# Macaron block: feed-forward, grouped causal attention, feed-forward, over eight entries

A Trainium2 kernel in raw Bass, and a series of changes to it. Each change is traced through the code, then its result is given.

The kernel runs a feed-forward layer, causal grouped attention and a second feed-forward layer on eight entries of 512 tokens. Its work is cut into stages `F`, `S`, `P` and `B`, and one `Step` works on up to four entries at once, each in a different stage; `TIMELINE` fixes the sequence of pieces, and every engine block walks it and issues its share of each piece. The tensor engine writes four `work` banks, three `st_ps` banks and `mix` in PSUM, the scalar and vector engines drain them, GpSimd does element-wise work in SBUF, and the sync engine issues the DMAs. All ordering between engines comes from counting semaphores: `filled` and `drained` per work bank, and one per kind of result, with wait values that `st.work` and `st.upto` compute from the number of entries finished before the step. Each layer norm has its own `bn`, `mv`, `rstd`, `xn`, `hi` and `lo` buffers, which are reused at every step.

## The inputs

The reference program's inputs, by name, type and shape:

~~~text
L0_attn_x: float32 [8, 512, 128]
L0_attn_Wq: float32 [128, 128]
L0_attn_bq: float32 [128]
L0_attn_Wk: float32 [128, 32]
L0_attn_bk: float32 [32]
L0_attn_Wv: float32 [128, 32]
L0_attn_bv: float32 [32]
L0_attn_ln_g: float32 [128]
L0_attn_ln_b: float32 [128]
L0_attn_Wo: float32 [128, 128]
L0_attn_bo: float32 [128]
L0_ffn_w_gate: int32 [384, 128]
L0_ffn_w_up: int32 [384, 128]
L0_ffn_w_down: int32 [128, 384]
~~~

## The kernel

This version passes the check below.

~~~python
from contextlib import ExitStack
import numpy as np
import concourse.bass as bass
from concourse import mybir
F32 = mybir.dt.float32
F16 = mybir.dt.float16
BF16 = mybir.dt.bfloat16
I32 = mybir.dt.int32
ALU = mybir.AluOpType
ACT = mybir.ActivationFunctionType
AX = mybir.AxisListType
P = 128
ENTRIES, TOKENS, D = 8, 512, 128
TILES = TOKENS // P
G, H, HD = 4, 4, 8
KB = 32
BLOCKS = TOKENS // KB
CHUNKS = 3
HIDDEN = CHUNKS * P
EPS = 1e-5
WSCALE = 2.0 ** -7
QSCALE = float(HD) ** -0.5
TANH_SCALE = 0.5 * 128.0 / 127.0
FFN_SCALE = 0.25 * (128.0 / 127.0) ** 3
MASKED = -1e30
PROBS_RING = 8
ADDED = 9
PACK = {}
_at = 0
for _name, _n in (("wqkv", G * P + 2 * P), ("wo", D), ("ln_b", P), ("bo", D),
                  ("bq", G), ("bk", 1), ("bv", 1), ("ln_g", 1), ("ident", P), ("mask_s", P), ("mask_t", P),
                  ("eye", KB), ("block", H * HD), ("low_q", 1), ("low_k", 1), ("neg_half", TILES), ("eps", TILES), ("minus_one", TILES), ("zero", 1)):
    PACK[_name] = (_at, _at + _n)
    _at += _n
PACKED = _at
SCORE_TILES = [(t, tuple(range(h, h + n))) for t in range(BLOCKS)
               for n in ((4 if t < 4 else 2 if t < 8 else 1),) for h in range(0, H, n)]
FIRST_HALF = sum(t < BLOCKS // 2 for t, _ in SCORE_TILES)
def spread(stage, pieces, start, end, cost=None):
    cost = cost or [1] * len(pieces)
    total, at, placed = sum(cost), 0, []
    for piece, c in zip(pieces, cost):
        placed.append((start + (end - start) * at / total, (stage,) + piece))
        at += c
    return placed
def timeline():
    placed = spread("S", [("keys", 0)] + [("queries", g) for g in range(G)] + [("values", 0)], *AT_PROJECTIONS)
    scores = spread("S", [("scores", s) for s in range(len(SCORE_TILES))], *AT_SCORES,
                    [KB * (t + 1) * len(heads) + 130 for t, heads in SCORE_TILES])
    placed += scores
    placed += [(scores[FIRST_HALF][0] - 1e-6, ("S", "maxima", 0)), (AT_SCORES[1], ("S", "maxima", 1))]
    probs = spread("P", [("probs", u) for u in range(BLOCKS)], *AT_PROBS,
                   [TOKENS - KB * u + 60 for u in range(BLOCKS)])
    placed += probs
    places = [at for at, _ in probs] + [AT_PROBS[1]] * 2
    placed += [(places[u + 1] + 1e-6, ("P", "mix", u)) for u in range(BLOCKS)]
    placed += [(at, ("B",) + piece) for at, piece in AT_BACK]
    placed += [(at, ("F",) + piece) for at, piece in AT_FRONT]
    return [item for _, item in sorted(placed, key=lambda x: x[0])]
AT_PROJECTIONS = (0.0, 0.07)
AT_SCORES = (0.11, 0.97)
AT_PROBS = (0.03, 0.95)
AT_BACK = [(0.04, ("sums", 0)), (0.10, ("turn_out", 0)), (0.14, ("stats", "inner")), (0.21, ("norm", "inner")),
           (0.24, ("turn", "inner")), (0.30, ("out_proj", 0)), (0.34, ("stats", "ln3")), (0.41, ("norm", "ln3")),
           (0.45, ("turn", "ln3")), (0.52, ("hidden", 0)), (0.55, ("gated", 0)), (0.59, ("parts", 0)),
           (0.60, ("hidden", 1)), (0.63, ("gated", 1)), (0.67, ("parts", 1)),
           (0.68, ("hidden", 2)), (0.71, ("gated", 2)), (0.75, ("parts", 2)), (0.85, ("down", 0))]
AT_FRONT = [(0.01, ("stats", "ln1")), (0.08, ("norm", "ln1")), (0.12, ("turn", "ln1")),
            (0.17, ("hidden", 0)), (0.20, ("gated", 0)), (0.25, ("parts", 0)),
            (0.26, ("hidden", 1)), (0.29, ("gated", 1)), (0.35, ("parts", 1)),
            (0.36, ("hidden", 2)), (0.39, ("gated", 2)), (0.44, ("parts", 2)), (0.55, ("down", 0)), (0.60, ("carry", 0)),
            (0.61, ("stats", "ln2")), (0.70, ("norm", "ln2")), (0.80, ("turn", "ln2"))]
def work_uses(item):
    stage, what, k = item
    n = {"keys": 1, "queries": 1, "values": 1, "scores": 1, "sums": 1, "turn_out": 2, "turn": 1,
         "hidden": 2, "down": 1, "out_proj": 1}.get(what, 0)
    return [(stage, what, k, j) for j in range(n)]
SCORE_BANKS, OTHER_BANKS = 2, 2
WORK = SCORE_BANKS + OTHER_BANKS
ST_BANKS = 3
STAGES = "FSPB"
NORM_ON_SCALAR = ("ln1", "ln2", "inner", "ln3")
TIMELINE = timeline()
USES = [u for item in TIMELINE for u in work_uses(item)]
SLOT = {u: i % SCORE_BANKS for i, u in enumerate(u for u in USES if u[1] == "scores")}
SLOT.update({u: SCORE_BANKS + i % OTHER_BANKS for i, u in enumerate(u for u in USES if u[1] != "scores")})
PER = {s: {stage: sum(1 for u in USES if SLOT[u] == s and u[0] == stage) for stage in STAGES}
       for s in range(WORK)}
UNITS = [(u, g, n) for u in range(BLOCKS) for n in (1 if TOKENS - KB * u > 256 else 2 if TOKENS - KB * u >= 128 else 4,)
         for g in range(0, G, n)]
assert len(UNITS) % ST_BANKS == 0
UNITS_UPTO = [sum(1 for v, _, _ in UNITS if v <= u) for u in range(BLOCKS)]
class Step:
    LEAD = {"F": 2, "S": 1, "P": 0, "B": -1}
    def __init__(self, b, parity):
        self.b, self.parity = b, parity
        self.before = {stage: b + lead for stage, lead in self.LEAD.items()}
        self.stages = STAGES
        if isinstance(b, int):
            self.stages = [stage for stage in STAGES if 0 <= self.before[stage] < ENTRIES]
            self.before = {stage: min(max(n, 0), ENTRIES) for stage, n in self.before.items()}
    def items(self):
        return [i for i in TIMELINE if i[0] in self.stages]
    def upto(self, stage, per, k):
        return self.before[stage] * per + k
    def work(self, use):
        s = SLOT[use]
        rank = sum(1 for u in USES[:USES.index(use) + 1] if SLOT[u] == s and u[0] in self.stages)
        return self.work_before(s) + rank
    def work_before(self, slot):
        if isinstance(self.b, int):
            return sum(n * PER[slot][stage] for stage, n in self.before.items())
        return self.b * sum(PER[slot].values()) + sum(PER[slot][stage] * lead for stage, lead in self.LEAD.items())
def wait_for(eng, sem, value):
    if not isinstance(value, int) or value > 0:
        eng.wait_ge(sem, value)
def macaron(nc, x, packed, wgu, wd, out):
    x_v = x.rearrange("e (i p) d -> e p i d", p=P)
    out_v = out.rearrange("e (i p) d -> e p i d", p=P)
    with ExitStack() as ctx:
        def sb(name, shape, dt=F32):
            return ctx.enter_context(nc.sbuf_tensor(name, [P] + shape, dt))
        def sem(name):
            return ctx.enter_context(nc.semaphore(name))
        params = sb("params", [PACKED])
        def par(name):
            a, z = PACK[name]
            return params[:, a:z]
        wgu_i = sb("wgu_i", [2 * HIDDEN], I32)
        wd_i = sb("wd_i", [HIDDEN], I32)
        wgu_s = sb("wgu_s", [2 * HIDDEN], F16)
        wd_s = sb("wd_s", [HIDDEN], F16)
        NQKV = G * P + 2 * P
        w_hi = sb("w_hi", [NQKV], F16)
        w_lo = sb("w_lo", [NQKV], F16)
        wo_g = sb("wo_g", [D])
        wo_hi = sb("wo_hi", [D], F16)
        wo_lo = sb("wo_lo", [D], F16)
        bo_all = sb("bo_all", [D])
        bq_s = sb("bq_s", [G])
        mask_s = sb("mask_s_b", [P], BF16)
        mask_t = sb("mask_t_b", [P], BF16)
        eye = sb("eye_b", [KB], BF16)
        ident = par("ident")
        WK, WV = G * P, G * P + P
        x_in = sb("x_in", [TILES, D])
        x_front = sb("x_front", [TILES, D])
        x_mid = sb("x_mid", [ENTRIES, TILES, D])
        x_att = sb("x_att", [TILES, D])
        y = sb("y", [TILES, D])
        ln = {}
        for name in ("ln1", "ln2", "inner", "ln3"):
            ln[name] = dict(
                bn=sb(f"{name}_bn", [TILES, 6]), mv=sb(f"{name}_mv", [TILES, 2]), rstd=sb(f"{name}_rstd", [TILES]),
                var=sb(f"{name}_var", [TILES]), s_var=sem(f"{name}_var_eps"),
                minus=sb(f"{name}_minus_rstd", [TILES]), s_minus=sem(f"{name}_minus_rstd_ready"),
                shift=sb(f"{name}_shift", [TILES]), s_shift=sem(f"{name}_shift_ready"),
                xn=sb(f"{name}_xn", [TILES, D]), hi=sb(f"{name}_hi", [TOKENS], F16), lo=sb(f"{name}_lo", [TOKENS], F16),
                s_bn=sem(f"{name}_tile_stats"), s_mv=sem(f"{name}_moments"), s_rstd=sem(f"{name}_rstd_ready"),
                s_xn=sem(f"{name}_normalised"), s_hi=sem(f"{name}_high_part"))
        gate = sb("gate", [1])
        attended = sb("attended", [TILES, D])
        ln["ln1"]["src"], ln["ln2"]["src"], ln["inner"]["src"], ln["ln3"]["src"] = x_in, x_front, attended, x_att
        ffn = {}
        for st in "FB":
            ffn[st] = dict(
                th=sb(f"{st}_th", [2, TOKENS]), a=sb(f"{st}_a", [2, TOKENS]), h=sb(f"{st}_h", [CHUNKS, TOKENS]),
                hi=sb(f"{st}_hhi", [CHUNKS, TOKENS], F16), lo=sb(f"{st}_hlo", [CHUNKS, TOKENS], F16),
                s_th=sem(f"{st}_tanh_ready"), s_hi=sem(f"{st}_hidden_high"), s_lo=sem(f"{st}_hidden_low"))
        q_hi = sb("q_hi", [2, TOKENS], F16)
        q_f = sb("q_f", [2, TOKENS])
        q_rows = sb("q_rows", [2, BLOCKS, G, KB], F16)
        k_rows = sb("k_rows", [TOKENS], F16)
        k_diag = sb("k_diag", [2, BLOCKS, H, KB], F16)
        v_turned = sb("v_turned", [TOKENS])
        v_diag = sb("v_diag", [2, BLOCKS, H * HD])
        m_all = sb("m_all", [2, H, 8])
        m_parts = sb("m_parts", [2, 2, KB], F16)
        m_turned = sb("m_turned", [2, 2, KB], F16)
        probs = sb("probs", [PROBS_RING, G, TOKENS])
        prob_sum = sb("prob_sum", [G, TOKENS])
        num_t = sb("num_t", [TOKENS])
        den_t = sb("den_t", [TOKENS])
        rden = sb("rden", [TILES * G * H])
        work = ctx.enter_context(nc.psum_tensor("work", [P, WORK, 512], F32))
        mix = ctx.enter_context(nc.psum_tensor("mix", [P, 512], F32))
        st_ps = ctx.enter_context(nc.psum_tensor("st_ps", [P, ST_BANKS, 512], F32))
        def bank(use):
            return work[:, SLOT[use], :]
        params_loaded, ints_loaded, x_loaded, y_free = sem("params_loaded"), sem("ints_loaded"), sem("x_loaded"), sem("y_free")
        weights_ready, wo_scaled, w_high, bias_product = sem("weights_ready"), sem("wo_scaled"), sem("w_high"), sem("bias_product")
        k_cleared = sem("k_diag_cleared")
        filled = [sem(f"work{s}_filled") for s in range(WORK)]
        drained = [sem(f"work{s}_drained") for s in range(WORK)]
        q_high, q_done, k_done, k_placed = sem("q_high"), sem("q_rows_ready"), sem("k_rows_ready"), sem("k_diag_ready")
        v_done = sem("v_diag_ready")
        m_high, m_split, m_turn, m_in_rows = sem("m_high"), sem("m_split"), sem("m_turned_ready"), sem("m_in_q_rows")
        st_filled, exp_done, mix_done, sum_done = sem("st_filled"), sem("exp_done"), sem("mix_done"), sem("prob_sum_done")
        num_out = sem("num_out")
        x_mid_done = sem("x_mid_done")
        SETUP = 9
        block = ctx.enter_context(nc.Block())
        def run(eng, piece):
            for b in range(-2, 1):
                step(eng, piece, Step(b, b % 2))
            with eng.Fori(1, 4, 2) as b:
                step(eng, piece, Step(b, 1))
                step(eng, piece, Step(b + 1, 0))
            for b in range(5, ENTRIES + 1):
                step(eng, piece, Step(b, b % 2))
        def st_tile(st, e, n, w):
            return st_ps[:, e % ST_BANKS, 0:n * w].rearrange("p (j w) -> p j w", w=w)
        def step(eng, piece, st):
            for item in st.items():
                piece(st, *item)
        def wait_drained(eng, st, use):
            eng.wait_ge(drained[SLOT[use]], st.work(use))
        def wait_filled(eng, st, use):
            eng.wait_ge(filled[SLOT[use]], st.work(use))
        @block.sync
        def _(sp):
            sp.dma_start(x_in[:, :, :], x_v[0]).then_inc(x_loaded, 16)
            sp.dma_start(params[:, :], packed).then_inc(params_loaded, 16)
            sp.dma_start(wgu_i[:, :], wgu).then_inc(ints_loaded, 16)
            sp.dma_start(wd_i[:, :], wd).then_inc(ints_loaded, 16)
            def piece(st, stage, what, k):
                if (stage, what) == ("F", "down") and (not isinstance(st.b, int) or st.b + 3 < ENTRIES):
                    wait_drained(sp, st, (stage, what, k, 0))
                    sp.dma_start(x_in[:, :, :], x_v[bass.ds(st.b + 3, 1)].rearrange("a p i d -> p (a i) d")
                                 ).then_inc(x_loaded, 16)
                if what == "maxima":
                    sp.wait_ge(m_turn, st.upto("S", 2, k + 1))
                    for g in range(G):
                        for part in range(2):
                            row = 3 * HD + part
                            sp.dma_start(
                                q_rows[row:row + 3 * KB + 1:KB, 1 - st.parity, 8 * k:8 * k + 8, g, :],
                                m_turned[KB * g:KB * g + KB, k, part, :]).then_inc(m_in_rows, 16)
                if (stage, what) == ("B", "down"):
                    wait_drained(sp, st, (stage, what, k, 0))
                    sp.dma_start(out_v[bass.ds(st.b - 1, 1)].rearrange("a p i d -> p (a i) d"), y[:, :, :]
                                 ).then_inc(y_free, 16)
            run(sp, piece)
            sp.wait_ge(y_free, 16 + 16 * ENTRIES)
        @block.tensor
        def _(pe):
            mm = nc.tensor.matmul
            pe.wait_ge(params_loaded, 16)
            mm(mix[:, 0:D], par("ln_b"), par("wo"), start=True, stop=True).then_inc(bias_product, 1)
            pe.wait_ge(weights_ready, SETUP)
            pe.wait_ge(k_cleared, 1)
            def begin(st, use):
                wait_for(pe, drained[SLOT[use]], st.work(use) - 1)
                return bank(use)
            def turn_tiles(st, use, src):
                ps = begin(st, use)
                for i in range(TILES):
                    last = nc.tensor.transpose(ps[:, P * i:P * i + P], src[:, P * i:P * i + P], ident)
                last.then_inc(filled[SLOT[use]], 1)
            def three_passes(ps, w_a, w_b, x_a, x_b, start):
                mm(ps, w_a, x_a, start=start, stop=False, skip_group_check=True)
                mm(ps, w_a, x_b, start=False, stop=False, skip_group_check=True)
                return mm(ps, w_b, x_a, start=False, stop=True, skip_group_check=True)
            def piece(st, stage, what, k):
                uses = work_uses((stage, what, k))
                if what in ("keys", "queries", "values"):
                    x2 = ln["ln2"]
                    a = {"keys": WK, "queries": P * k, "values": WV}[what]
                    if what == "keys":
                        s = SLOT[("F", "turn", "ln2", 0)]
                        pe.wait_ge(drained[s], st.work_before(s))
                    ps = begin(st, uses[0])
                    three_passes(ps, w_hi[:, a:a + P], w_lo[:, a:a + P], x2["hi"][:, :], x2["lo"][:, :], True
                                 ).then_inc(filled[SLOT[uses[0]]], 1)
                elif what == "scores":
                    t, heads = SCORE_TILES[k]
                    n = KB * (t + 1)
                    if k == 0:
                        pe.wait_ge(q_done, st.upto("S", G, G))
                        pe.wait_ge(k_placed, st.upto("S", 1, 1))
                    ps = begin(st, uses[0])
                    for j, h in enumerate(heads):
                        mm(ps[:, n * j:n * j + n], q_rows[:, 1 - st.parity, t, :, :], k_diag[:, 1 - st.parity, 0:t + 1, h, :],
                           start=(j == 0), stop=False, skip_group_check=True)
                    diag = ps[:, 0:n * len(heads)].rearrange("p (j n) -> p j n", n=n)[:, :, n - KB:n]
                    mm(diag, mask_s[:, :], eye[:, :].unsqueeze(1).to_broadcast([P, len(heads), KB]),
                       start=False, stop=True, skip_group_check=True).then_inc(filled[SLOT[uses[0]]], 1)
                elif what == "probs":
                    if k == 0:
                        pe.wait_ge(m_in_rows, st.upto("P", 2 * 2 * G * 16, 2 * 2 * G * 16))
                    w = TOKENS - KB * k
                    for e, (u, g, n) in enumerate(UNITS):
                        if u != k:
                            continue
                        wait_for(pe, exp_done, st.upto("P", len(UNITS), e + 1 - ST_BANKS))
                        o = st_tile(st, e, n, w)
                        for j in range(n):
                            mm(o[:, j, :], k_diag[:, st.parity, u, :, :], q_rows[:, st.parity, u:BLOCKS, g + j, :],
                               start=(j == 0), stop=False, skip_group_check=True)
                        mm(o[:, :, 0:KB], mask_t[:, :], eye[:, :].unsqueeze(1).to_broadcast([P, n, KB]),
                           start=False, stop=True, skip_group_check=True).then_inc(st_filled, 1)
                elif what == "mix":
                    w = TOKENS - KB * k
                    pe.wait_ge(exp_done, st.upto("P", len(UNITS), UNITS_UPTO[k]))
                    if k == 0:
                        pe.wait_ge(v_done, st.upto("P", 1, 1))
                        wait_for(pe, num_out, st.upto("P", 1, 0))
                    for g in range(G):
                        last = mm(mix[KB * g:KB * g + KB, KB * k:TOKENS], v_diag[:, st.parity, k, :], probs[:, k % PROBS_RING, g, 0:w],
                                  start=(k == 0), stop=(k == BLOCKS - 1), skip_group_check=True)
                    last.then_inc(mix_done, 1)
                elif what == "sums":
                    pe.wait_ge(sum_done, st.upto("B", ADDED, ADDED))
                    ps = begin(st, uses[0])
                    for g in range(G):
                        mm(ps[KB * g:KB * g + KB, :], par("block"), prob_sum[:, g, :], start=True, stop=False,
                           skip_group_check=True)
                    for u in range(ADDED, BLOCKS):
                        for g in range(G):
                            last = mm(ps[KB * g:KB * g + KB, KB * u:TOKENS], par("block"),
                                      probs[:, u % PROBS_RING, g, 0:TOKENS - KB * u], start=False, stop=(u == BLOCKS - 1),
                                      skip_group_check=True)
                    last.then_inc(filled[SLOT[uses[0]]], 1)
                elif what == "turn_out":
                    pe.wait_ge(num_out, st.upto("B", 1, 1))
                    turn_tiles(st, uses[0], num_t)
                    wait_drained(pe, st, ("B", "sums", 0, 0))
                    turn_tiles(st, uses[1], den_t)
                elif what == "turn":
                    L = ln[k]
                    pe.wait_ge(L["s_xn"], st.upto(stage, 1, 1))
                    turn_tiles(st, uses[0], L["xn"][:, :, :].rearrange("p i d -> p (i d)"))
                elif what == "hidden":
                    L, F = ln["ln1" if stage == "F" else "ln3"], ffn[stage]
                    if k == 0:
                        wait_low(st, "ln1" if stage == "F" else "ln3")
                    for j in range(2):
                        ps = begin(st, uses[j])
                        w = wgu_s[:, HIDDEN * j + P * k:HIDDEN * j + P * k + P]
                        mm(ps, w, L["hi"][:, :], start=True, stop=False)
                        mm(ps, w, L["lo"][:, :], start=False, stop=True).then_inc(filled[SLOT[uses[j]]], 1)
                elif what == "down":
                    F = ffn[stage]
                    pe.wait_ge(F["s_lo"], st.upto(stage, CHUNKS, CHUNKS))
                    ps = begin(st, uses[0])
                    for i in range(TILES):
                        for c in range(CHUNKS):
                            for part in ("hi", "lo"):
                                first, stop = (i == 0 and c == 0 and part == "hi"), (c == CHUNKS - 1 and part == "lo")
                                last = mm(ps[:, P * i:P * i + P], F[part][:, c, P * i:P * i + P], wd_s[:, P * c:P * c + P],
                                          start=first, stop=stop, skip_group_check=True)
                    last.then_inc(filled[SLOT[uses[0]]], 1)
                elif what == "out_proj":
                    L = ln["inner"]
                    wait_low(st, "inner")
                    ps = begin(st, uses[0])
                    for i in range(TILES):
                        o, t = ps[:, P * i:P * i + P], slice(P * i, P * i + P)
                        mm(o, L["hi"][:, t], wo_hi[:, :], start=(i == 0), stop=False, skip_group_check=True)
                        mm(o, L["hi"][:, t], wo_lo[:, :], start=False, stop=False, skip_group_check=True)
                        last = mm(o, L["lo"][:, t], wo_hi[:, :], start=False, stop=True, skip_group_check=True)
                    last.then_inc(filled[SLOT[uses[0]]], 1)
            def wait_low(st, name):
                wait_drained(pe, st, ("F" if name == "ln1" else "B", "turn", name, 0))
            run(pe, piece)
        @block.scalar
        def _(act):
            activate = nc.scalar.activation
            act.wait_ge(weights_ready, SETUP)
            def piece(st, stage, what, k):
                uses = work_uses((stage, what, k))
                if what in ("keys", "queries"):
                    if what == "keys":
                        i, scale, bias = 0, 1.0, par("bk")
                        wait_for(act, q_done, st.upto("S", G, 0))
                    else:
                        i, scale, bias = (k + 1) % 2, QSCALE, bq_s[:, k:k + 1]
                        if k == 1:
                            act.wait_ge(k_done, st.upto("S", 1, 1))
                        elif k > 1:
                            act.wait_ge(q_done, st.upto("S", G, k - 1))
                    wait_filled(act, st, uses[0])
                    activate(q_hi[:, i, :], bank(uses[0]), ACT.Identity, bias=bias, scale=scale).then_inc(q_high, 1)
                    activate(q_f[:, i, :], bank(uses[0]), ACT.Identity, bias=bias, scale=scale
                             ).then_inc(drained[SLOT[uses[0]]], 1)
                elif what == "values":
                    wait_filled(act, st, uses[0])
                    activate(v_turned[:, :], bank(uses[0]), ACT.Identity, bias=par("bv")).then_inc(drained[SLOT[uses[0]]], 1)
                elif what == "probs":
                    w = TOKENS - KB * k
                    wait_for(act, mix_done, st.upto("P", BLOCKS, k + 1 - PROBS_RING))
                    if k >= PROBS_RING:
                        act.wait_ge(sum_done, st.upto("P", ADDED, min(max(k + 1 - PROBS_RING, 2), ADDED)))
                    elif k == 0:
                        wait_for(act, sum_done, st.upto("P", ADDED, 0))
                    for e, (u, g, n) in enumerate(UNITS):
                        if u != k:
                            continue
                        act.wait_ge(st_filled, st.upto("P", len(UNITS), e + 1))
                        activate(probs[:, k % PROBS_RING, g:g + n, 0:w], st_tile(st, e, n, w), ACT.Exp
                                 ).then_inc(exp_done, 1)
                elif what == "norm" and k in NORM_ON_SCALAR:
                    L = ln[k]
                    act.wait_ge(L["s_shift"], st.upto(stage, 1, 1))
                    for i in range(TILES):
                        last = activate(L["xn"][:, i, :], L["src"][:, i, :], ACT.Identity, bias=L["shift"][:, i:i + 1],
                                        scale=L["rstd"][:, i:i + 1])
                    last.then_inc(L["s_xn"], 1)
                elif what == "sums":
                    act.wait_ge(mix_done, st.upto("B", BLOCKS, BLOCKS))
                    nc.scalar.copy(num_t[:, :], mix[:, :]).then_inc(num_out, 1)
                    wait_filled(act, st, uses[0])
                    nc.scalar.copy(den_t[:, :], bank(uses[0])).then_inc(drained[SLOT[uses[0]]], 1)
                elif what == "turn":
                    wait_filled(act, st, uses[0])
                    nc.scalar.copy(ln[k]["hi"][:, :], bank(uses[0])).then_inc(ln[k]["s_hi"], 1)
                elif what == "hidden":
                    F = ffn[stage]
                    wait_filled(act, st, uses[0])
                    activate(F["th"][:, k % 2, :], bank(uses[0]), ACT.Tanh, scale=TANH_SCALE).then_inc(F["s_th"], 1)
                elif what == "parts":
                    F = ffn[stage]
                    wait_drained(act, st, (stage, "hidden", k, 1))
                    nc.scalar.copy(F["hi"][:, k, :], F["h"][:, k, :]).then_inc(F["s_hi"], 1)
            run(act, piece)
        @block.vector
        def _(dve):
            v = nc.vector
            dve.wait_ge(params_loaded, 16)
            v.tensor_copy(w_hi[:, :], par("wqkv")).then_inc(w_high, 1)
            v.tensor_scalar(wo_g[:, :], par("wo"), par("ln_g"), None, ALU.mult).then_inc(wo_scaled, 1)
            v.tensor_copy(mask_s[:, :], par("mask_s")).then_inc(weights_ready, 1)
            v.tensor_copy(mask_t[:, :], par("mask_t")).then_inc(weights_ready, 1)
            v.tensor_copy(eye[:, :], par("eye")).then_inc(weights_ready, 1)
            v.tensor_scalar(bq_s[:, :], par("bq"), QSCALE, None, ALU.mult).then_inc(weights_ready, 1)
            dve.wait_ge(w_high, 1)
            v.tensor_tensor(w_lo[:, :], par("wqkv"), w_hi[:, :], ALU.subtract).then_inc(weights_ready, 1)
            dve.wait_ge(wo_scaled, 1)
            v.tensor_copy(wo_hi[:, :], wo_g[:, :]).then_inc(w_high, 1)
            dve.wait_ge(w_high, 2)
            v.tensor_tensor(wo_lo[:, :], wo_g[:, :], wo_hi[:, :], ALU.subtract).then_inc(weights_ready, 1)
            dve.wait_ge(bias_product, 1)
            v.tensor_tensor(bo_all[:, :], mix[:, 0:D], par("bo"), ALU.add).then_inc(weights_ready, 1)
            dve.wait_ge(ints_loaded, 32)
            v.tensor_scalar(wgu_s[:, :], wgu_i[:, :], WSCALE, None, ALU.mult).then_inc(weights_ready, 1)
            v.tensor_scalar(wd_s[:, :], wd_i[:, :], WSCALE, None, ALU.mult).then_inc(weights_ready, 1)
            dve.wait_ge(weights_ready, SETUP)
            dve.wait_ge(k_cleared, 1)
            def piece(st, stage, what, k):
                uses = work_uses((stage, what, k))
                if what in ("keys", "queries"):
                    wait_drained(dve, st, uses[0])
                    i = 0 if what == "keys" else (k + 1) % 2
                    o, low, s = ((k_rows[:, :].rearrange("p (u c) -> p u c", c=KB), par("low_k"), k_done)
                                 if what == "keys" else (q_rows[:, 1 - st.parity, :, k, :], par("low_q"), q_done))
                    v.scalar_tensor_tensor(out=o, in0=q_hi[:, i, :].rearrange("p (u c) -> p u c", c=KB), scalar=low,
                                           in1=q_f[:, i, :].rearrange("p (u c) -> p u c", c=KB),
                                           op0=ALU.mult, op1=ALU.add).then_inc(s, 1)
                if what == "keys":
                    dve.wait_ge(k_done, st.upto("S", 1, 1))
                    for h in range(H):
                        r = slice(KB * h, KB * h + KB)
                        last = v.tensor_copy(k_diag[r, 1 - st.parity, :, h, :], k_rows[r, :].rearrange("p (u c) -> p u c", c=KB))
                    last.then_inc(k_placed, 1)
                elif what == "values":
                    wait_drained(dve, st, uses[0])
                    v.transpose(v_diag[:, 1 - st.parity, :, :].rearrange("p u c -> p (u c)"), v_turned[:, :]).then_inc(v_done, 1)
                elif what == "scores":
                    t, heads = SCORE_TILES[k]
                    n, nh = KB * (t + 1), len(heads)
                    wait_filled(dve, st, uses[0])
                    v.tensor_reduce(m_all[:, t // 8, heads[0]:heads[0] + nh, t % 8],
                                    bank(uses[0])[:, 0:n * nh].rearrange("p (j n) -> p j n", n=n), AX.X, ALU.max
                                    ).then_inc(drained[SLOT[uses[0]]], 1)
                elif what == "maxima":
                    last_tile = (FIRST_HALF if k == 0 else len(SCORE_TILES)) - 1
                    wait_drained(dve, st, ("S", "scores", last_tile, 0))
                    m = m_all[:, k, :, :].rearrange("p h t -> p (h t)")
                    v.tensor_copy(m_parts[:, k, 0, :], m).then_inc(m_high, 1)
                    dve.wait_ge(m_high, st.upto("S", 2, k + 1))
                    v.tensor_tensor(m_parts[:, k, 1, :], m, m_parts[:, k, 0, :], ALU.subtract).then_inc(m_split, 1)
                    dve.wait_ge(m_split, st.upto("S", 2, k + 1))
                    wait_for(dve, m_in_rows, st.upto("S", 4 * G * 16, 0))
                    v.transpose(m_turned[:, k, :, :].rearrange("p a c -> p (a c)"),
                                m_parts[:, k, :, :].rearrange("p a c -> p (a c)")).then_inc(m_turn, 1)
                elif what == "carry":
                    dve.wait_ge(drained[SLOT[("F", "down", 0, 0)]], st.work(("F", "down", 0, 0)))
                    v.tensor_tensor(entry(x_mid, st.b + 2), x_front[:, :, :],
                                    bo_all[:, :].unsqueeze(1).to_broadcast([P, TILES, D]), ALU.add).then_inc(x_mid_done, 1)
                elif what == "turn_out":
                    wait_filled(dve, st, uses[1])
                    v.reciprocal(rden[:, :], bank(uses[1]).rearrange("p (c d) -> p c d", d=HD)[:, :, 0]
                                 ).then_inc(drained[SLOT[uses[1]]], 1)
                    wait_drained(dve, st, uses[1])
                    v.tensor_tensor(attended[:, :, :].rearrange("p i (c d) -> p (i c) d", d=HD),
                                    bank(uses[0]).rearrange("p (c d) -> p c d", d=HD),
                                    rden[:, :].unsqueeze(2).to_broadcast([P, TILES * G * H, HD]), ALU.mult
                                    ).then_inc(drained[SLOT[uses[0]]], 1)
                elif what == "stats":
                    L = ln[k]
                    if k == "ln1":
                        dve.wait_ge(x_loaded, st.upto("F", 16, 16))
                    else:
                        wait_drained(dve, st, {"ln2": ("F", "down", 0, 0), "inner": ("B", "turn_out", 0, 0),
                                               "ln3": ("B", "out_proj", 0, 0)}[k])
                    for i in range(TILES):
                        v.bn_stats(L["bn"][:, i, :], L["src"][:, i, :]).then_inc(L["s_bn"], 1)
                    dve.wait_ge(L["s_bn"], st.upto(stage, TILES, TILES))
                    v.memset(gate[:, :], 0.0)
                    for i in range(TILES):
                        v.bn_aggr(L["mv"][:, i, :], L["bn"][:, i, :]).then_inc(L["s_mv"], 1)
                elif what == "norm" and k not in NORM_ON_SCALAR:
                    L = ln[k]
                    dve.wait_ge(L["s_rstd"], st.upto(stage, 1, 1))
                    for i in range(TILES):
                        last = v.tensor_scalar(L["xn"][:, i, :], L["src"][:, i, :], L["mv"][:, i, 0:1], L["rstd"][:, i:i + 1],
                                               ALU.subtract, ALU.mult)
                    last.then_inc(L["s_xn"], 1)
                elif what == "turn":
                    L = ln[k]
                    dve.wait_ge(L["s_hi"], st.upto(stage, 1, 1))
                    v.tensor_tensor(L["lo"][:, :], bank(uses[0]), L["hi"][:, :], ALU.subtract
                                    ).then_inc(drained[SLOT[uses[0]]], 1)
                elif what == "gated":
                    uses = work_uses((stage, "hidden", k))
                    F = ffn[stage]
                    dve.wait_ge(F["s_th"], st.upto(stage, CHUNKS, k + 1))
                    v.scalar_tensor_tensor(out=F["a"][:, k % 2, :], in0=F["th"][:, k % 2, :], scalar=1.0, in1=bank(uses[0]),
                                           op0=ALU.add, op1=ALU.mult).then_inc(drained[SLOT[uses[0]]], 1)
                    wait_filled(dve, st, uses[1])
                    wait_drained(dve, st, uses[0])
                    v.tensor_tensor(F["h"][:, k, :], F["a"][:, k % 2, :], bank(uses[1]), ALU.mult
                                    ).then_inc(drained[SLOT[uses[1]]], 1)
                elif what == "down":
                    wait_filled(dve, st, uses[0])
                    if stage == "B":
                        dve.wait_ge(y_free, 16 + st.upto("B", 16, 0))
                    else:
                        wait_for(dve, x_mid_done, st.upto("F", 1, 0))
                    o, res = (x_front, x_in) if stage == "F" else (y, x_att)
                    v.scalar_tensor_tensor(out=flat(o), in0=bank(uses[0]), scalar=FFN_SCALE, in1=flat(res),
                                           op0=ALU.mult, op1=ALU.add).then_inc(drained[SLOT[uses[0]]], 1)
                elif what == "out_proj":
                    wait_filled(dve, st, uses[0])
                    dve.wait_ge(x_mid_done, st.upto("B", 1, 1))
                    v.tensor_tensor(x_att[:, :, :], bank(uses[0]).rearrange("p (i d) -> p i d", d=D), entry(x_mid, st.b - 1),
                                    ALU.add).then_inc(drained[SLOT[uses[0]]], 1)
            def entry(t, e):
                return t[:, e] if isinstance(e, int) else t[:, bass.ds(e, 1)].rearrange("p e i d -> p (e i) d")
            def flat(t):
                return t[:, :, :].rearrange("p i d -> p (i d)")
            run(dve, piece)
        @block.gpsimd
        def _(pool):
            g_ = nc.gpsimd
            g_.memset(k_diag[:, :, :, :, :], 0.0).then_inc(k_cleared, 1)
            g_.memset(y[:, 0, 0:1], 0.0).then_inc(y_free, 16)
            pool.wait_ge(weights_ready, SETUP)
            def piece(st, stage, what, k):
                uses = work_uses((stage, what, k))
                if what == "mix" and k < ADDED:
                    w = TOKENS - KB * k
                    pool.wait_ge(exp_done, st.upto("P", len(UNITS), UNITS_UPTO[k]))
                    e = probs[:, k % PROBS_RING, :, 0:w]
                    if k == 0:
                        if "B" in st.stages:
                            wait_filled(pool, st, ("B", "sums", 0, 0))
                        g_.tensor_tensor(prob_sum[:, :, 0:KB], e[:, :, 0:KB],
                                         par("zero").unsqueeze(2).to_broadcast([P, G, KB]), ALU.add).then_inc(sum_done, 1)
                    elif k == 1:
                        g_.tensor_tensor(prob_sum[:, :, KB:TOKENS], probs[:, 0, :, KB:TOKENS], e, ALU.add).then_inc(sum_done, 1)
                    else:
                        pool.wait_ge(sum_done, st.upto("P", ADDED, k))
                        o = prob_sum[:, :, KB * k:TOKENS]
                        g_.tensor_tensor(o, o, e, ALU.add).then_inc(sum_done, 1)
                elif what == "stats":
                    L = ln[k]
                    pool.wait_ge(L["s_mv"], st.upto(stage, TILES, TILES))
                    g_.tensor_tensor(L["var"][:, :], L["mv"][:, :, 1], par("eps"), ALU.add).then_inc(L["s_var"], 1)
                    pool.wait_ge(L["s_var"], st.upto(stage, 1, 1))
                    g_.tensor_tensor(L["rstd"][:, :], L["var"][:, :], par("neg_half"), ALU.pow).then_inc(L["s_rstd"], 1)
                    if k in NORM_ON_SCALAR:
                        pool.wait_ge(L["s_rstd"], st.upto(stage, 1, 1))
                        g_.tensor_tensor(L["minus"][:, :], L["rstd"][:, :], par("minus_one"), ALU.mult).then_inc(L["s_minus"], 1)
                        pool.wait_ge(L["s_minus"], st.upto(stage, 1, 1))
                        g_.tensor_tensor(L["shift"][:, :], L["mv"][:, :, 0], L["minus"][:, :], ALU.mult).then_inc(L["s_shift"], 1)
                elif what == "parts":
                    F = ffn[stage]
                    pool.wait_ge(F["s_hi"], st.upto(stage, CHUNKS, k + 1))
                    g_.tensor_tensor(F["lo"][:, k, :], F["h"][:, k, :], F["hi"][:, k, :], ALU.subtract).then_inc(F["s_lo"], 1)
            run(pool, piece)
    return nc
def layout(inputs):
    f = {n[len("L0_attn_"):]: np.asarray(a) for n, a in inputs.items() if n.startswith("L0_attn_")}
    one = np.float32
    def rows(w, keep):
        o = np.zeros(w.shape[:-2] + (H, 4, HD), one)
        for slot in range(3):
            o[..., slot, :] = w
        return o.reshape(keep + (-1,))
    wq, wk = rows(f["Wq"].reshape(D, G, H, HD), (D,)), rows(f["Wk"].reshape(D, H, HD), (D,))
    bq = rows(f["bq"].reshape(G, H, HD), (G,)).T
    wv, bv = np.zeros((D, H, H, HD), one), np.zeros((H, H, HD), one)
    for h in range(H):
        wv[:, h, h], bv[h, h] = f["Wv"][:, HD * h:HD * h + HD], f["bv"][HD * h:HD * h + HD]
    bk = rows(f["bk"].reshape(H, HD), ())
    bk = bk.reshape(H, 4, HD)
    bk[:, 3, 0:2] = -1.0
    row = np.arange(P)
    slot = (row // HD) % 4
    a, k = np.arange(P)[:, None], np.arange(P)[None, :] % KB
    cols = {
        "wqkv": np.concatenate([wq, wk, wv.reshape(D, P)], 1), "wo": f["Wo"], "ln_b": np.repeat(f["ln_b"][:, None], P, 1),
        "bo": np.repeat(f["bo"][None], P, 0), "bv": bv.reshape(P, 1), "bq": bq, "bk": bk.reshape(P, 1),
        "ln_g": f["ln_g"][:, None], "ident": np.eye(P, dtype=one),
        "mask_s": np.where((a < KB) & (a > k), one(MASKED), one(0)),
        "mask_t": np.where((a < KB) & (a < k), one(MASKED), one(0)),
        "eye": np.eye(P, KB, dtype=one), "block": (row[:, None] // KB == np.arange(H * HD)[None] // HD).astype(one),
        "low_q": np.where(slot == 2, one(-1), one(0))[:, None], "low_k": np.where(slot == 1, one(-1), one(0))[:, None],
        "neg_half": np.full((P, TILES), -0.5, one), "eps": np.full((P, TILES), EPS, one),
        "minus_one": np.full((P, TILES), -1, one), "zero": np.zeros((P, 1), one),
    }
    packed = np.empty((P, PACKED), one)
    for name, (lo, hi) in PACK.items():
        packed[:, lo:hi] = cols[name]
    wg, wu, wd = (np.asarray(inputs["L0_ffn_" + n]) for n in ("w_gate", "w_up", "w_down"))
    wgu = np.ascontiguousarray(np.concatenate([wg, wu], 0).T)
    wd = np.ascontiguousarray(wd.T.reshape(CHUNKS, P, D).transpose(1, 0, 2).reshape(P, HIDDEN))
    return np.ascontiguousarray(f["x"]), packed, wgu, wd
def kernel(**inputs):
    import concourse.bacc as bacc
    from concourse.bass_utils import run_bass_kernel_spmd
    nc = bacc.Bacc("TRN2", target_bir_lowering=False, num_devices=1)
    arrays, args = {}, []
    for name, a in zip(("x", "packed", "wgu", "wd"), layout(inputs)):
        arrays[name] = a
        args.append(nc.dram_tensor(name, a.shape, mybir.dt.from_np(a.dtype), kind="ExternalInput").ap())
    out = nc.dram_tensor("out", (ENTRIES, TOKENS, D), F32, kind="ExternalOutput").ap()
    macaron(nc, *args, out)
    r = run_bass_kernel_spmd(nc, [arrays], core_ids=[0])
    return r.results[0]["out"]
~~~

## The check

Each version is built for the chip and then run in the instruction-level simulator with its race detector on. The run must end, and the outputs must be finite and agree with the reference within bounds. A version can fail by a data race (a PSUM bank conflict among them), a semaphore race, a deadlock, NaN or inf, wrong values, a read of memory that it has not written, or a refusal by the build. The simulator fills memory that was never written with NaN and refuses most reads of bytes that still belong to an earlier tile.

## Change 1, to the kernel above

~~~diff
--- before.py
+++ after.py
@@ -509,7 +509,7 @@
                     v.memset(gate[:, :], 0.0)
                     for i in range(TILES):
                         v.bn_aggr(L["mv"][:, i, :], L["bn"][:, i, :]).then_inc(L["s_mv"], 1)
-                elif what == "norm" and k not in NORM_ON_SCALAR:
+                elif what == "norm":
                     L = ln[k]
                     dve.wait_ge(L["s_rstd"], st.upto(stage, 1, 1))
                     for i in range(TILES):
~~~

The vector block's `norm` branch loses its `k not in NORM_ON_SCALAR` condition and so runs for every layer norm, while the scalar block's `norm` branch stays as it was. Two things are to be checked: whether each `L["xn"]` is written by one engine or by engines ordered against each other, and whether `s_xn` rises per step by the one that `st.upto(stage, 1, 1)` counts.

`NORM_ON_SCALAR` names all four layer norms, so the scalar block's `elif what == "norm" and k in NORM_ON_SCALAR:` runs for each of them, and now the vector block's `elif what == "norm":` does too. In the step with b = -2 the vector engine waits for ln1's `s_rstd` at 1 and writes `L["xn"][:, i, :]` for four tiles. The scalar engine waits for `s_shift` at 1 and writes the same four slices. GpSimd raises `s_shift` after waiting for `s_mv` at 4, which puts the scalar engine behind the four `bn_aggr` and behind no `tensor_scalar` of the `norm` branch. The two engines' writes of tile 0 are unordered: a data race on ln1's `xn`.

Both branches end in `last.then_inc(L["s_xn"], 1)`, so `s_xn` rises by two per step against the one in `st.upto(stage, 1, 1)`. In this first step the second fault admits the transposes after one engine's four writes. By then that engine has written every slice, so any write a transpose could clash with already clashes with those, and the pair of writes is met first.

Verdict: it fails with a data race.

Result: the version failed with a data race.

~~~text
RaceCondition: Single-core race (core 0)
WRITE(ln1_xn) without proper synchronization with prior op WRITE(ln1_xn) which is DVE instruction #22, but this WRITE is only synchronized with DVE instructions through #21.
Prior Instruction I-5757 : DVE TensorScalarPtr wait:S[ln1_rstd_ready]>=1 out=[dt.float32@ln1_xn_set:[[512, 128], [1, 128]]] in=[dt.float32@x_in_set:[[512, 128], [1, 128]], dt.float32@ln1_mv_set:[[8, 128], [1, 1]], dt.float32@ln1_rstd_set:[[4, 128], [1, 1]]] op0=AluOpType.subtract reverse0=False op1=AluOpType.mult reverse1=False apply_transpose=False is_tensor_scalar_addr=False is_scalar_tensor_tensor=False is_tensor_tensor_scan=False negate_second_output=False 
[cut]
~~~

## Change 2, to the kernel above

~~~diff
--- before.py
+++ after.py
@@ -29,7 +29,7 @@
 _at = 0
 for _name, _n in (("wqkv", G * P + 2 * P), ("wo", D), ("ln_b", P), ("bo", D),
                   ("bq", G), ("bk", 1), ("bv", 1), ("ln_g", 1), ("ident", P), ("mask_s", P), ("mask_t", P),
-                  ("eye", KB), ("block", H * HD), ("low_q", 1), ("low_k", 1), ("neg_half", TILES), ("eps", TILES), ("minus_one", TILES), ("zero", 1)):
+                  ("eye", KB), ("block", H * HD), ("low_q", 1), ("low_k", 1), ("neg_half", TILES), ("eps", TILES), ("zero", 1)):
     PACK[_name] = (_at, _at + _n)
     _at += _n
 PACKED = _at
@@ -79,14 +79,13 @@
 WORK = SCORE_BANKS + OTHER_BANKS
 ST_BANKS = 3
 STAGES = "FSPB"
-NORM_ON_SCALAR = ("ln1", "ln2", "inner", "ln3")
 TIMELINE = timeline()
 USES = [u for item in TIMELINE for u in work_uses(item)]
 SLOT = {u: i % SCORE_BANKS for i, u in enumerate(u for u in USES if u[1] == "scores")}
 SLOT.update({u: SCORE_BANKS + i % OTHER_BANKS for i, u in enumerate(u for u in USES if u[1] != "scores")})
 PER = {s: {stage: sum(1 for u in USES if SLOT[u] == s and u[0] == stage) for stage in STAGES}
        for s in range(WORK)}
-UNITS = [(u, g, n) for u in range(BLOCKS) for n in (1 if TOKENS - KB * u > 256 else 2 if TOKENS - KB * u >= 128 else 4,)
+UNITS = [(u, g, n) for u in range(BLOCKS) for n in (max(k for k in (1, 2, 4) if k == 1 or k * (TOKENS - KB * u) < 512),)
          for g in range(0, G, n)]
 assert len(UNITS) % ST_BANKS == 0
 UNITS_UPTO = [sum(1 for v, _, _ in UNITS if v <= u) for u in range(BLOCKS)]
@@ -153,8 +152,6 @@
             ln[name] = dict(
                 bn=sb(f"{name}_bn", [TILES, 6]), mv=sb(f"{name}_mv", [TILES, 2]), rstd=sb(f"{name}_rstd", [TILES]),
                 var=sb(f"{name}_var", [TILES]), s_var=sem(f"{name}_var_eps"),
-                minus=sb(f"{name}_minus_rstd", [TILES]), s_minus=sem(f"{name}_minus_rstd_ready"),
-                shift=sb(f"{name}_shift", [TILES]), s_shift=sem(f"{name}_shift_ready"),
                 xn=sb(f"{name}_xn", [TILES, D]), hi=sb(f"{name}_hi", [TOKENS], F16), lo=sb(f"{name}_lo", [TOKENS], F16),
                 s_bn=sem(f"{name}_tile_stats"), s_mv=sem(f"{name}_moments"), s_rstd=sem(f"{name}_rstd_ready"),
                 s_xn=sem(f"{name}_normalised"), s_hi=sem(f"{name}_high_part"))
@@ -399,13 +396,6 @@
                         act.wait_ge(st_filled, st.upto("P", len(UNITS), e + 1))
                         activate(probs[:, k % PROBS_RING, g:g + n, 0:w], st_tile(st, e, n, w), ACT.Exp
                                  ).then_inc(exp_done, 1)
-                elif what == "norm" and k in NORM_ON_SCALAR:
-                    L = ln[k]
-                    act.wait_ge(L["s_shift"], st.upto(stage, 1, 1))
-                    for i in range(TILES):
-                        last = activate(L["xn"][:, i, :], L["src"][:, i, :], ACT.Identity, bias=L["shift"][:, i:i + 1],
-                                        scale=L["rstd"][:, i:i + 1])
-                    last.then_inc(L["s_xn"], 1)
                 elif what == "sums":
                     act.wait_ge(mix_done, st.upto("B", BLOCKS, BLOCKS))
                     nc.scalar.copy(num_t[:, :], mix[:, :]).then_inc(num_out, 1)
@@ -509,7 +499,7 @@
                     v.memset(gate[:, :], 0.0)
                     for i in range(TILES):
                         v.bn_aggr(L["mv"][:, i, :], L["bn"][:, i, :]).then_inc(L["s_mv"], 1)
-                elif what == "norm" and k not in NORM_ON_SCALAR:
+                elif what == "norm":
                     L = ln[k]
                     dve.wait_ge(L["s_rstd"], st.upto(stage, 1, 1))
                     for i in range(TILES):
@@ -579,11 +569,6 @@
                     g_.tensor_tensor(L["var"][:, :], L["mv"][:, :, 1], par("eps"), ALU.add).then_inc(L["s_var"], 1)
                     pool.wait_ge(L["s_var"], st.upto(stage, 1, 1))
                     g_.tensor_tensor(L["rstd"][:, :], L["var"][:, :], par("neg_half"), ALU.pow).then_inc(L["s_rstd"], 1)
-                    if k in NORM_ON_SCALAR:
-                        pool.wait_ge(L["s_rstd"], st.upto(stage, 1, 1))
-                        g_.tensor_tensor(L["minus"][:, :], L["rstd"][:, :], par("minus_one"), ALU.mult).then_inc(L["s_minus"], 1)
-                        pool.wait_ge(L["s_minus"], st.upto(stage, 1, 1))
-                        g_.tensor_tensor(L["shift"][:, :], L["mv"][:, :, 0], L["minus"][:, :], ALU.mult).then_inc(L["s_shift"], 1)
                 elif what == "parts":
                     F = ffn[stage]
                     pool.wait_ge(F["s_hi"], st.upto(stage, CHUNKS, k + 1))
@@ -618,7 +603,7 @@
         "eye": np.eye(P, KB, dtype=one), "block": (row[:, None] // KB == np.arange(H * HD)[None] // HD).astype(one),
         "low_q": np.where(slot == 2, one(-1), one(0))[:, None], "low_k": np.where(slot == 1, one(-1), one(0))[:, None],
         "neg_half": np.full((P, TILES), -0.5, one), "eps": np.full((P, TILES), EPS, one),
-        "minus_one": np.full((P, TILES), -1, one), "zero": np.zeros((P, 1), one),
+        "zero": np.zeros((P, 1), one),
     }
     packed = np.empty((P, PACKED), one)
     for name, (lo, hi) in PACK.items():
~~~

All four normalisations move from the scalar to the vector engine, the `minus`, `shift` and `minus_one` data go, and `UNITS` groups heads by `k * (TOKENS - KB * u) < 512`. Two things are to be checked: whether `L["mv"]` and `L["rstd"]` hold their values until the vector engine's `tensor_scalar` has read them, and whether the new `len(UNITS)` is a multiple of `ST_BANKS`.

`bn_aggr` writes `L["mv"]` and raises `s_mv` four times a step. GpSimd waits for `st.upto(stage, TILES, TILES)`, writes `L["rstd"]` with `ALU.pow` and raises `s_rstd`, on which the vector engine's `norm` waits. The fourth `tensor_scalar` raises `s_xn`; the tensor engine's `turn` waits for it and fills a bank; the scalar copy of that bank raises `s_hi`; the vector engine waits for `s_hi` in its own `turn` branch. Only past that wait does it reach the next step's `bn_aggr`, and GpSimd's next `pow` needs their `s_mv`. Both buffers hold until they are read.

The block width is w = 512 - 32u. Under `< 512`, a group of 2 needs w below 256 and a group of 4 needs w below 128. Blocks 0 to 8 take n = 1, which gives 36 units; blocks 9 to 12 take n = 2, which gives 8; blocks 13 to 15 take n = 4, which gives 3. The total is 47 = 3 * 15 + 2, so `assert len(UNITS) % ST_BANKS == 0` compares 2 with 0. It stands at module level and stops the program before `macaron` emits any instruction.

Verdict: the build refuses it.

Result: the version was refused by the build.

~~~text
AssertionError: 
  line 90, in <module>: assert len(UNITS) % ST_BANKS == 0
~~~

## Change 3, to the kernel above

~~~diff
--- before.py
+++ after.py
@@ -29,7 +29,7 @@
 _at = 0
 for _name, _n in (("wqkv", G * P + 2 * P), ("wo", D), ("ln_b", P), ("bo", D),
                   ("bq", G), ("bk", 1), ("bv", 1), ("ln_g", 1), ("ident", P), ("mask_s", P), ("mask_t", P),
-                  ("eye", KB), ("block", H * HD), ("low_q", 1), ("low_k", 1), ("neg_half", TILES), ("eps", TILES), ("minus_one", TILES), ("zero", 1)):
+                  ("eye", KB), ("block", H * HD), ("low_q", 1), ("low_k", 1), ("neg_half", TILES), ("eps", TILES), ("zero", 1)):
     PACK[_name] = (_at, _at + _n)
     _at += _n
 PACKED = _at
@@ -79,7 +79,6 @@
 WORK = SCORE_BANKS + OTHER_BANKS
 ST_BANKS = 3
 STAGES = "FSPB"
-NORM_ON_SCALAR = ("ln1", "ln2", "inner", "ln3")
 TIMELINE = timeline()
 USES = [u for item in TIMELINE for u in work_uses(item)]
 SLOT = {u: i % SCORE_BANKS for i, u in enumerate(u for u in USES if u[1] == "scores")}
@@ -153,8 +152,6 @@
             ln[name] = dict(
                 bn=sb(f"{name}_bn", [TILES, 6]), mv=sb(f"{name}_mv", [TILES, 2]), rstd=sb(f"{name}_rstd", [TILES]),
                 var=sb(f"{name}_var", [TILES]), s_var=sem(f"{name}_var_eps"),
-                minus=sb(f"{name}_minus_rstd", [TILES]), s_minus=sem(f"{name}_minus_rstd_ready"),
-                shift=sb(f"{name}_shift", [TILES]), s_shift=sem(f"{name}_shift_ready"),
                 xn=sb(f"{name}_xn", [TILES, D]), hi=sb(f"{name}_hi", [TOKENS], F16), lo=sb(f"{name}_lo", [TOKENS], F16),
                 s_bn=sem(f"{name}_tile_stats"), s_mv=sem(f"{name}_moments"), s_rstd=sem(f"{name}_rstd_ready"),
                 s_xn=sem(f"{name}_normalised"), s_hi=sem(f"{name}_high_part"))
@@ -399,13 +396,6 @@
                         act.wait_ge(st_filled, st.upto("P", len(UNITS), e + 1))
                         activate(probs[:, k % PROBS_RING, g:g + n, 0:w], st_tile(st, e, n, w), ACT.Exp
                                  ).then_inc(exp_done, 1)
-                elif what == "norm" and k in NORM_ON_SCALAR:
-                    L = ln[k]
-                    act.wait_ge(L["s_shift"], st.upto(stage, 1, 1))
-                    for i in range(TILES):
-                        last = activate(L["xn"][:, i, :], L["src"][:, i, :], ACT.Identity, bias=L["shift"][:, i:i + 1],
-                                        scale=L["rstd"][:, i:i + 1])
-                    last.then_inc(L["s_xn"], 1)
                 elif what == "sums":
                     act.wait_ge(mix_done, st.upto("B", BLOCKS, BLOCKS))
                     nc.scalar.copy(num_t[:, :], mix[:, :]).then_inc(num_out, 1)
@@ -509,7 +499,7 @@
                     v.memset(gate[:, :], 0.0)
                     for i in range(TILES):
                         v.bn_aggr(L["mv"][:, i, :], L["bn"][:, i, :]).then_inc(L["s_mv"], 1)
-                elif what == "norm" and k not in NORM_ON_SCALAR:
+                elif what == "norm":
                     L = ln[k]
                     dve.wait_ge(L["s_rstd"], st.upto(stage, 1, 1))
                     for i in range(TILES):
@@ -579,11 +569,6 @@
                     g_.tensor_tensor(L["var"][:, :], L["mv"][:, :, 1], par("eps"), ALU.add).then_inc(L["s_var"], 1)
                     pool.wait_ge(L["s_var"], st.upto(stage, 1, 1))
                     g_.tensor_tensor(L["rstd"][:, :], L["var"][:, :], par("neg_half"), ALU.pow).then_inc(L["s_rstd"], 1)
-                    if k in NORM_ON_SCALAR:
-                        pool.wait_ge(L["s_rstd"], st.upto(stage, 1, 1))
-                        g_.tensor_tensor(L["minus"][:, :], L["rstd"][:, :], par("minus_one"), ALU.mult).then_inc(L["s_minus"], 1)
-                        pool.wait_ge(L["s_minus"], st.upto(stage, 1, 1))
-                        g_.tensor_tensor(L["shift"][:, :], L["mv"][:, :, 0], L["minus"][:, :], ALU.mult).then_inc(L["s_shift"], 1)
                 elif what == "parts":
                     F = ffn[stage]
                     pool.wait_ge(F["s_hi"], st.upto(stage, CHUNKS, k + 1))
@@ -618,7 +603,7 @@
         "eye": np.eye(P, KB, dtype=one), "block": (row[:, None] // KB == np.arange(H * HD)[None] // HD).astype(one),
         "low_q": np.where(slot == 2, one(-1), one(0))[:, None], "low_k": np.where(slot == 1, one(-1), one(0))[:, None],
         "neg_half": np.full((P, TILES), -0.5, one), "eps": np.full((P, TILES), EPS, one),
-        "minus_one": np.full((P, TILES), -1, one), "zero": np.zeros((P, 1), one),
+        "zero": np.zeros((P, 1), one),
     }
     packed = np.empty((P, PACKED), one)
     for name, (lo, hi) in PACK.items():
~~~

All four normalisations move from the scalar engine to the vector engine's `tensor_scalar`, and `NORM_ON_SCALAR`, `minus`, `shift`, `minus_one` and their semaphores are removed. Two things are to be checked: whether each `L["xn"]` is rewritten only after the tensor engine's previous `turn` has read it, and whether `L["mv"]` and `L["rstd"]` stay unchanged from the wait on `s_rstd` until `tensor_scalar` has read them.

Each step's `turn` reads `L["xn"]` with four transposes, and `last.then_inc(filled[SLOT[use]], 1)` sits on the fourth. The Trainium skill's TensorE page says that matmuls complete in program order, and a transpose is a matmul there, so the count covers all four reads. The scalar copy waits for that bank and raises `s_hi`; the vector engine's `turn` branch has `dve.wait_ge(L["s_hi"], st.upto(stage, 1, 1))`. Its next `norm` of the same name comes a step later in its own stream, after that wait, so `xn` is rewritten only once read.

The vector engine's wait on `s_rstd` follows GpSimd's `pow`, which follows `s_mv` at four per step, so `mv` and `rstd` are complete. The last `tensor_scalar` raises `s_xn` by one, and the skill's PSUM page calls the VectorE queue a strict FIFO, so the three before it are covered. The transposes wait for `s_xn`, and `s_hi` follows them. The next `bn_aggr` stands behind the `s_hi` wait, and the next `pow` behind that `bn_aggr`'s `s_mv`. Neither buffer changes before it is read.

Verdict: it passes the check.

Result: the version passed the check.

## Change 4, on top of change 3

~~~diff
--- before.py
+++ after.py
@@ -85,9 +85,8 @@
 SLOT.update({u: SCORE_BANKS + i % OTHER_BANKS for i, u in enumerate(u for u in USES if u[1] != "scores")})
 PER = {s: {stage: sum(1 for u in USES if SLOT[u] == s and u[0] == stage) for stage in STAGES}
        for s in range(WORK)}
-UNITS = [(u, g, n) for u in range(BLOCKS) for n in (1 if TOKENS - KB * u > 256 else 2 if TOKENS - KB * u >= 128 else 4,)
+UNITS = [(u, g, n) for u in range(BLOCKS) for n in (max(k for k in (1, 2, 4) if k == 1 or k * (TOKENS - KB * u) <= 512),)
          for g in range(0, G, n)]
-assert len(UNITS) % ST_BANKS == 0
 UNITS_UPTO = [sum(1 for v, _, _ in UNITS if v <= u) for u in range(BLOCKS)]
 class Step:
     LEAD = {"F": 2, "S": 1, "P": 0, "B": -1}
~~~

`UNITS` now takes for each block the largest head group whose scores fit in 512 columns, and the assertion on `len(UNITS) % ST_BANKS` is removed. Two things are to be checked: whether each unit's `st_tile` stays within one bank of `st_ps`, and whether the `exp_done` wait covers the last reader of bank `e % ST_BANKS` when `e` restarts at the next entry.

`st_tile` takes columns `0:n * w` of bank `e % ST_BANKS`, and a bank of `st_ps` has 512 fp32 columns. With w = 512 - 32u, blocks 0 to 7 take n = 1 and at most 512 columns. Blocks 8 to 11 take n = 2, giving 512, 448, 384 and 320. Blocks 12 to 15 take n = 4, giving 512, 384, 256 and 128. Every tile ends inside its bank.

There are 32 + 8 + 4 = 44 units, and 44 = 3 * 14 + 2. Units 42 and 43 use banks 0 and 1, and so do units 0 and 1 of the next entry. After n entries those wait for `exp_done` at 44n - 2 and 44n - 1, while the last readers of the two banks raise it to 44n - 1 and 44n: each wait is one short. The tensor engine's own stream covers the gap. `("P", "mix", 15)` of the previous entry, placed just after 0.95 in its step, waits with `UNITS_UPTO[k]` = 44, that is for 44n, before the next step's first `probs` piece. Inside an entry, the wait for e - 2 more covers unit e - 3, the bank's previous user.

Verdict: it passes the check.

Result: the version passed the check.
